# Last batch tile: the pair layer, hidden-layer transposes and second layer reworked into column halves that overlap with evacuation

A Trainium2 kernel in raw Bass, reviewed for correctness before it was run.

## The reference

~~~python
import numpy as np
import jax
import jax.numpy as jnp
def _softmax(x, axis=-1):
    return jax.nn.softmax(x, axis=axis)
def _gelu(x):
    return jax.nn.gelu(x, approximate=True)
def _silu(x):
    return jax.nn.silu(x)
def _sigmoid(x):
    return jax.nn.sigmoid(x)
def _layernorm(x, axis=-1, eps=1e-05):
    m = jnp.mean(x, axis=axis, keepdims=True)
    v = jnp.var(x, axis=axis, keepdims=True)
    return (x - m) / jnp.sqrt(v + eps)
def _scatter_add(tgt, idx, src, axis=0):
    return tgt.at[idx].add(src)
def _segment_sum(src, seg, n):
    return jax.ops.segment_sum(src, seg, n)
kernel_name = 'mk_dlrm_tower_d1_rec_r8_9e8956'
def setup_inputs(seed: int=0):
    np.random.seed(seed)
    _w = jnp.asarray
    def _rec_inputs():
        import jax
        import jax.numpy as jnp
        _tk = jax.random.key(seed)
        dense_ctx = jax.random.normal(jax.random.fold_in(_tk, 190), (512, 16), jnp.float32)
        ids = jnp.stack([jax.random.randint(jax.random.fold_in(_tk, 200 + f), (512,), 0, v, jnp.int32) for f, v in enumerate([1000, 1000, 125000, 1250, 1000, 12500, 1250, 1250, 1000, 12500, 1000, 1250, 1250, 1250, 1000, 1000, 1000, 1000, 12500, 12500, 1000, 1250, 1250, 1250, 12500, 12500, 1000])], axis=1)
        tbl_0 = 0.05 * jax.random.normal(jax.random.fold_in(_tk, 500 + 0), (1000, 128), jnp.float32)
        tbl_1 = 0.05 * jax.random.normal(jax.random.fold_in(_tk, 500 + 1), (1000, 128), jnp.float32)
        tbl_2 = 0.05 * jax.random.normal(jax.random.fold_in(_tk, 500 + 2), (125000, 128), jnp.float32)
        tbl_3 = 0.05 * jax.random.normal(jax.random.fold_in(_tk, 500 + 3), (1250, 128), jnp.float32)
        tbl_4 = 0.05 * jax.random.normal(jax.random.fold_in(_tk, 500 + 4), (1000, 128), jnp.float32)
        tbl_5 = 0.05 * jax.random.normal(jax.random.fold_in(_tk, 500 + 5), (12500, 128), jnp.float32)
        tbl_6 = 0.05 * jax.random.normal(jax.random.fold_in(_tk, 500 + 6), (1250, 128), jnp.float32)
        tbl_7 = 0.05 * jax.random.normal(jax.random.fold_in(_tk, 500 + 7), (1250, 128), jnp.float32)
        tbl_8 = 0.05 * jax.random.normal(jax.random.fold_in(_tk, 500 + 8), (1000, 128), jnp.float32)
        tbl_9 = 0.05 * jax.random.normal(jax.random.fold_in(_tk, 500 + 9), (12500, 128), jnp.float32)
        tbl_10 = 0.05 * jax.random.normal(jax.random.fold_in(_tk, 500 + 10), (1000, 128), jnp.float32)
        tbl_11 = 0.05 * jax.random.normal(jax.random.fold_in(_tk, 500 + 11), (1250, 128), jnp.float32)
        tbl_12 = 0.05 * jax.random.normal(jax.random.fold_in(_tk, 500 + 12), (1250, 128), jnp.float32)
        tbl_13 = 0.05 * jax.random.normal(jax.random.fold_in(_tk, 500 + 13), (1250, 128), jnp.float32)
        tbl_14 = 0.05 * jax.random.normal(jax.random.fold_in(_tk, 500 + 14), (1000, 128), jnp.float32)
        tbl_15 = 0.05 * jax.random.normal(jax.random.fold_in(_tk, 500 + 15), (1000, 128), jnp.float32)
        tbl_16 = 0.05 * jax.random.normal(jax.random.fold_in(_tk, 500 + 16), (1000, 128), jnp.float32)
        tbl_17 = 0.05 * jax.random.normal(jax.random.fold_in(_tk, 500 + 17), (1000, 128), jnp.float32)
        tbl_18 = 0.05 * jax.random.normal(jax.random.fold_in(_tk, 500 + 18), (12500, 128), jnp.float32)
        tbl_19 = 0.05 * jax.random.normal(jax.random.fold_in(_tk, 500 + 19), (12500, 128), jnp.float32)
        tbl_20 = 0.05 * jax.random.normal(jax.random.fold_in(_tk, 500 + 20), (1000, 128), jnp.float32)
        tbl_21 = 0.05 * jax.random.normal(jax.random.fold_in(_tk, 500 + 21), (1250, 128), jnp.float32)
        tbl_22 = 0.05 * jax.random.normal(jax.random.fold_in(_tk, 500 + 22), (1250, 128), jnp.float32)
        tbl_23 = 0.05 * jax.random.normal(jax.random.fold_in(_tk, 500 + 23), (1250, 128), jnp.float32)
        tbl_24 = 0.05 * jax.random.normal(jax.random.fold_in(_tk, 500 + 24), (12500, 128), jnp.float32)
        tbl_25 = 0.05 * jax.random.normal(jax.random.fold_in(_tk, 500 + 25), (12500, 128), jnp.float32)
        tbl_26 = 0.05 * jax.random.normal(jax.random.fold_in(_tk, 500 + 26), (1000, 128), jnp.float32)
        _rk = jax.random.fold_in(_tk, 7)
        W_top1 = 0.0161733 * jax.random.normal(jax.random.fold_in(_tk, 801), (3823, 512), jnp.float32)
        W_top2 = 0.0441942 * jax.random.normal(jax.random.fold_in(_tk, 802), (512, 256), jnp.float32)
        W_top3 = 0.0625 * jax.random.normal(jax.random.fold_in(_tk, 803), (256, 1), jnp.float32)
        b_top1 = jnp.zeros((512,), jnp.float32)
        b_top2 = jnp.zeros((256,), jnp.float32)
        return (dense_ctx, ids, tbl_0, tbl_1, tbl_2, tbl_3, tbl_4, tbl_5, tbl_6, tbl_7, tbl_8, tbl_9, tbl_10, tbl_11, tbl_12, tbl_13, tbl_14, tbl_15, tbl_16, tbl_17, tbl_18, tbl_19, tbl_20, tbl_21, tbl_22, tbl_23, tbl_24, tbl_25, tbl_26, W_top1, b_top1, W_top2, b_top2, W_top3)
    dense_ctx, ids, tbl_0, tbl_1, tbl_2, tbl_3, tbl_4, tbl_5, tbl_6, tbl_7, tbl_8, tbl_9, tbl_10, tbl_11, tbl_12, tbl_13, tbl_14, tbl_15, tbl_16, tbl_17, tbl_18, tbl_19, tbl_20, tbl_21, tbl_22, tbl_23, tbl_24, tbl_25, tbl_26, W_top1, b_top1, W_top2, b_top2, W_top3 = _rec_inputs()
    def _L0_rec_setup():
        import jax, jax.numpy as jnp
        import numpy as np
        NUM_FEATURES = 27
        FEATURE_DIM = 128
        BATCH = 2048
        _TRIU_I, _TRIU_J = np.triu_indices(NUM_FEATURES, k=1)
        key = jax.random.key(seed)
        embeddings = jax.random.normal(key, (BATCH, NUM_FEATURES, FEATURE_DIM), dtype=jnp.float32)
        return {'embeddings': embeddings}
    _L0_rec_all = _L0_rec_setup()
    _L0_rec_in = {k: v for k, v in _L0_rec_all.items() if k in ()}
    del _L0_rec_all
    return {'dense_ctx': dense_ctx, 'ids': ids, 'tbl_0': tbl_0, 'tbl_1': tbl_1, 'tbl_2': tbl_2, 'tbl_3': tbl_3, 'tbl_4': tbl_4, 'tbl_5': tbl_5, 'tbl_6': tbl_6, 'tbl_7': tbl_7, 'tbl_8': tbl_8, 'tbl_9': tbl_9, 'tbl_10': tbl_10, 'tbl_11': tbl_11, 'tbl_12': tbl_12, 'tbl_13': tbl_13, 'tbl_14': tbl_14, 'tbl_15': tbl_15, 'tbl_16': tbl_16, 'tbl_17': tbl_17, 'tbl_18': tbl_18, 'tbl_19': tbl_19, 'tbl_20': tbl_20, 'tbl_21': tbl_21, 'tbl_22': tbl_22, 'tbl_23': tbl_23, 'tbl_24': tbl_24, 'tbl_25': tbl_25, 'tbl_26': tbl_26, 'W_top1': W_top1, 'b_top1': b_top1, 'W_top2': W_top2, 'b_top2': b_top2, 'W_top3': W_top3}
def reference(dense_ctx, ids, tbl_0, tbl_1, tbl_2, tbl_3, tbl_4, tbl_5, tbl_6, tbl_7, tbl_8, tbl_9, tbl_10, tbl_11, tbl_12, tbl_13, tbl_14, tbl_15, tbl_16, tbl_17, tbl_18, tbl_19, tbl_20, tbl_21, tbl_22, tbl_23, tbl_24, tbl_25, tbl_26, W_top1, b_top1, W_top2, b_top2, W_top3):
    import jax
    import jax.numpy as jnp
    def _L0_rec_ref(embeddings):
        import jax, jax.numpy as jnp
        import numpy as np
        NUM_FEATURES = 27
        FEATURE_DIM = 128
        BATCH = 2048
        _TRIU_I, _TRIU_J = np.triu_indices(NUM_FEATURES, k=1)
        B = embeddings.shape[0]
        interactions = jnp.einsum('bfd,bgd->bfg', embeddings, embeddings)
        flat_interactions = interactions[:, _TRIU_I, _TRIU_J]
        flat_embeddings = embeddings.reshape(B, -1)
        return jnp.concatenate([flat_embeddings, flat_interactions], axis=1)
    e = jnp.stack([tbl_0[ids[:, 0]], tbl_1[ids[:, 1]], tbl_2[ids[:, 2]], tbl_3[ids[:, 3]], tbl_4[ids[:, 4]], tbl_5[ids[:, 5]], tbl_6[ids[:, 6]], tbl_7[ids[:, 7]], tbl_8[ids[:, 8]], tbl_9[ids[:, 9]], tbl_10[ids[:, 10]], tbl_11[ids[:, 11]], tbl_12[ids[:, 12]], tbl_13[ids[:, 13]], tbl_14[ids[:, 14]], tbl_15[ids[:, 15]], tbl_16[ids[:, 16]], tbl_17[ids[:, 17]], tbl_18[ids[:, 18]], tbl_19[ids[:, 19]], tbl_20[ids[:, 20]], tbl_21[ids[:, 21]], tbl_22[ids[:, 22]], tbl_23[ids[:, 23]], tbl_24[ids[:, 24]], tbl_25[ids[:, 25]], tbl_26[ids[:, 26]]], axis=1)
    z = _L0_rec_ref(e)
    z = z.reshape(z.shape[0], -1)
    h = jnp.concatenate([z, dense_ctx], axis=1)
    h = jnp.maximum(h @ W_top1 + b_top1, 0.0)
    h = jnp.maximum(h @ W_top2 + b_top2, 0.0)
    y = h @ W_top3
    return y
_drawn_inputs = setup_inputs
def setup_inputs(seed=0):
    import zlib
    import numpy as np
    out = dict(_drawn_inputs(seed))
    spreads = {'b_top1': (0.0, 0.1), 'b_top2': (0.0, 0.1)}
    factors = {}
    for name, (base, spread) in spreads.items():
        noise = np.random.default_rng([zlib.crc32(name.encode()), seed]).standard_normal(out[name].shape)
        drawn = base * np.exp(spread * noise) if base else spread * noise
        out[name] = jnp.asarray(drawn.astype(out[name].dtype))
    for name, factor in factors.items():
        out[name] = (out[name] * factor).astype(out[name].dtype)
    return out
~~~

## The kernel before

This version passed the check below.

~~~python
import concourse.bass as bass
from concourse import mybir
from contextlib import ExitStack
def dlrm_tower(nc, dense_ctx, ids, tables, W_top1, b_top1, W_top2, b_top2, W_top3, y_out):
    f32, f32r, i32 = mybir.dt.float32, mybir.dt.float32r, mybir.dt.int32
    ALU = mybir.AluOpType
    ACT = mybir.ActivationFunctionType
    P = 128
    B, F = ids.shape
    D = tables[0].shape[1]
    CTX = dense_ctx.shape[1]
    H1, H2 = W_top2.shape
    NT = B // P
    QF = 4
    NQ = -(-F // QF)
    RING = 14
    SPG = 4
    ROWS = P // SPG
    NG = P // SPG
    GP = 8
    PG = NG // GP
    FM = F + F % 2
    GM = SPG * FM
    GSTEP = 256
    CI = -(-(F + 1) // 4)
    CTX_AT = 3 * ROWS
    PER_DMA = 2
    STAGE_A, STAGE_Y = 10, 6
    STAGE = STAGE_A + STAGE_Y
    PAIR0 = F * D
    CTX0 = PAIR0 + F * (F - 1) // 2
    HC = H1 // P
    MC = H2 // P
    assert B == NT * P and D == P and CTX < ROWS and H1 == 512 and H2 == 256 and F == 4 * CI - 1 and F <= ROWS
    assert STAGE_Y * H1 <= NG * GM
    def pair_row(f):
        return PAIR0 + f * (F - 1) - f * (f - 1) // 2
    def place(f):
        return divmod(f, CI)
    def quad_features(q):
        return range(QF * q, min(QF * q + QF, F))
    ctx = ExitStack()
    with ctx:
        sizes = [("w_hi", F * H1), ("w_lo", F * H1), ("e", 2 * P * ROWS), ("wp", 2 * CI * H1), ("x", 2 * CI * P),
                 ("y", NG * GM), ("stage_a", STAGE_A * H1), ("w2", HC * H2), ("rows", RING * D), ("ident", P),
                 ("ids_sb", NT * F), ("ctx_sb", NT * CTX), ("b2", 8), ("w3", 8)]
        home, end = {}, -(-nc.sbuf_base // 32) * 32
        for name, n in sizes:
            home[name] = end
            end += -(-4 * n // 32) * 32
        def sb(name, shape, dt, at=None):
            return nc.alloc_sbuf_tensor_at(name, shape, dt, offset=home[name] if at is None else at)
        def sem(name):
            return ctx.enter_context(nc.semaphore(name))
        w_hi = sb("w_hi", [P, F, H1], f32r)
        w_lo = sb("w_lo", [P, F, H1], f32r)
        e = sb("e", [P, 2, P, ROWS], f32r)
        wp = sb("wp", [P, 2, CI, H1], f32r)
        w_pairs = sb("w_pairs", [P, CI, H1], f32, at=home["wp"] + 4 * CI * H1)
        x = sb("x", [P, 2, CI, P], f32r)
        x_hi, x_lo = x[:, 0, :, :], x[:, 1, :, :]
        y = sb("y", [P, NG * GM], f32)
        y_groups = y[:, :].rearrange("p (g m) -> p g m", m=GM)
        h1 = y[:, 0:H1]
        stage_y = y[:, 0:STAGE_Y * H1].rearrange("p (s n) -> p s n", n=H1)
        stage_a = sb("stage_a", [P, STAGE_A * H1], f32)
        x_full = stage_a[:, 0:CI * P].rearrange("p (c b) -> p c b", c=CI)
        h1T = stage_a[:, 2 * H1:3 * H1].rearrange("p (c b) -> p c b", c=HC)
        h2T = stage_a[:, 3 * H1:3 * H1 + MC * P].rearrange("p (m b) -> p m b", m=MC)
        y_row = stage_a[0:1, 4 * H1:4 * H1 + P]
        stage_s = stage_a[:, :].rearrange("p (s n) -> p s n", n=H1)
        w2 = sb("w2", [P, HC, H2], f32)
        rows = sb("rows", [P, RING, D], f32)
        ident = sb("ident", [P, P], f32)
        ids_sb = sb("ids_sb", [P, NT, F], i32)
        ctx_sb = sb("ctx_sb", [P, NT, CTX], f32)
        b2 = sb("b2", [P, MC], f32)
        w3 = sb("w3", [P, MC], f32)
        h1_ps = [ctx.enter_context(nc.psum_tensor(f"h1_ps{i}", [P, H1], f32)) for i in range(2)]
        tp_ps = [ctx.enter_context(nc.psum_tensor(f"tp_ps{i}", [P, QF, P], f32)) for i in range(2)]
        gram_ps = ctx.enter_context(nc.psum_tensor("gram_ps", [P, 4 * 512], f32))
        w_ps = [gram_ps[:, 512 * i:512 * i + H1] for i in range(4)]
        h1T_ps = [gram_ps[:, 512 * i:512 * i + HC // 2 * P] for i in range(2)]
        def h2T_ps(t, m):
            bank = m + 2 * (t == NT - 2)
            return gram_ps[:, 512 * bank:512 * bank + P]
        def y_ps(t):
            return h1_ps[t % 2][0:1, 0:P] if t == NT - 2 else gram_ps[0:1, 512 * MC:512 * MC + P]
        ids0_loaded = sem("ids0_loaded")
        ids_loaded = sem("ids_loaded")
        ctx_loaded = sem("ctx_loaded")
        ident_zeroed = sem("ident_zeroed")
        ident_ready = sem("ident_ready")
        pads_ready = sem("pads_ready")
        rows_landed = [sem(f"rows_landed{i}") for i in range(RING)]
        w_landed = [sem(f"w_landed{i}") for i in range(STAGE // PER_DMA)]
        pairs_zeroed = sem("pairs_zeroed")
        pairs_loaded = sem("pairs_loaded")
        w_hi_ready = sem("w_hi_ready")
        w_lo_ready = sem("w_lo_ready")
        w_copied = sem("w_copied")
        small_loaded = sem("small_loaded")
        transposed = sem("transposed")
        e_hi_ready = sem("e_hi_ready")
        e_lo_ready = sem("e_lo_ready")
        gram_done = sem("gram_done")
        e_used = sem("e_used")
        half_a_ready = sem("half_a_ready")
        y_sum_ready = sem("y_sum_ready")
        x_zeroed = sem("x_zeroed")
        x_act_moved = sem("x_act_moved")
        x_dve_moved = sem("x_dve_moved")
        x_pool_moved = sem("x_pool_moved")
        x_hi_ready = sem("x_hi_ready")
        x_lo_ready = sem("x_lo_ready")
        wp_hi_ready = sem("wp_hi_ready")
        wp_lo_ready = sem("wp_lo_ready")
        h1_done = sem("h1_done")
        h1_ready = sem("h1_ready")
        h1_transposed = sem("h1_transposed")
        h1T_dve_ready = sem("h1T_dve_ready")
        h1T_act_ready = sem("h1T_act_ready")
        h2_done = sem("h2_done")
        h2_act_ready = sem("h2_act_ready")
        h2_dve_ready = sem("h2_dve_ready")
        y_done = sem("y_done")
        y_ready = sem("y_ready")
        y_stored = sem("y_stored")
        def features(part, f0, f1):
            return e[:, part, :, f0:f1].rearrange("p b f -> p f b")
        def stage(c, n=1):
            s = c % STAGE
            return stage_s[:, s:s + n, :] if s < STAGE_A else stage_y[:, s - STAGE_A:s - STAGE_A + n, :]
        def w_sem(c):
            return w_landed[c % STAGE // PER_DMA]
        def w_count(c):
            return 16 * (c // STAGE + 1)
        def gram_view(part, b):
            banks = gram_ps[:, part % 2 * PG * GSTEP:(part % 2 + 1) * PG * GSTEP]
            return banks.rearrange("p (g m) -> p g m", m=GSTEP)[:, :, b * GM:(b + 1) * GM]
        def moves(half, s):
            gs = slice(half * NG // 2, (half + 1) * NG // 2)
            for q in range(4):
                n = min(CI, F - CI * q)
                to = x_full[ROWS * q:ROWS * q + F, 0:n, :].rearrange("p c (g s) -> p c g s", s=SPG)
                at = s * FM + CI * q
                yield to[:, :, gs, s], y_groups[ROWS * s:ROWS * s + F, gs, at:at + n].rearrange("p g c -> p c g")
        def pair_weight_loads():
            for f in range(F - 1):
                q, c = place(f)
                yield w_pairs[ROWS * q + f + 1:ROWS * q + F, c, :], W_top1[pair_row(f):pair_row(f) + F - 1 - f, :]
            for q in range(4):
                f = 0
                while f < min(CI * (q + 1), F) - 1:
                    g0, g1 = max(CI * q, f + 1), min(CI * (q + 1), F)
                    c = place(g0)[1]
                    at = pair_row(f) + g0 - f - 1
                    if f + 1 < g0 and f + 2 < CI * q + 1:
                        step = pair_row(f + 1) - pair_row(f) - 1
                        src = W_top1[at:at + 2 * step, :].rearrange("(a c) n -> a c n", a=2)[:, 0:g1 - g0, :]
                        yield w_pairs[ROWS * q + f:ROWS * q + f + 2, c:c + g1 - g0, :], src
                        f += 2
                    else:
                        src = W_top1[at:at + g1 - g0, :].rearrange("(a c) n -> a c n", a=1)
                        yield w_pairs[ROWS * q + f:ROWS * q + f + 1, c:c + g1 - g0, :], src
                        f += 1
            yield w_pairs[CTX_AT:CTX_AT + CTX, CI - 1, :], W_top1[CTX0:CTX0 + CTX, :]
            yield w_pairs[CTX_AT + CTX:CTX_AT + CTX + 1, CI - 1, :], b_top1.rearrange("(a n) -> a n", a=1)
        X_RUNS = [(P, 0, 3), (P, 3, CI - 1), (CTX_AT, CI - 1, CI)]
        NR = len(X_RUNS)
        def run_of(part, run):
            partitions, c0, c1 = run
            return part[0:partitions, c0:c1, :]
        N_PAIR_LOADS = len(list(pair_weight_loads()))
        block = ctx.enter_context(nc.Block())
        @block.sync
        def _(sp):
            ids_v = ids.rearrange("(t p) f -> p t f", p=P)
            sp.dma_start(ids_sb[:, 0, :], ids_v[:, 0, :]).then_inc(ids0_loaded, 16)
            for c in range(0, F, PER_DMA):
                n = min(PER_DMA, F - c)
                if c >= STAGE:
                    sp.wait_ge(w_lo_ready, c + n - STAGE)
                if c >= 6:
                    sp.wait_ge(rows_landed[(c - 6) % RING], 16 * ((c - 6) // RING + 1))
                sp.dma_start(stage(c, n),
                             W_top1[c * D:(c + n) * D, :].rearrange("(c p) n -> p c n", p=P)).then_inc(w_sem(c), 16)
                if c == 0:
                    sp.dma_start(ids_sb[:, 1:NT, :], ids_v[:, 1:NT, :]).then_inc(ids_loaded, 16)
                    sp.dma_start(ctx_sb[:, :, :], dense_ctx.rearrange("(t p) f -> p t f", p=P)).then_inc(ctx_loaded, 16)
            sp.wait_ge(pairs_zeroed, 1)
            for dst, src in pair_weight_loads():
                sp.dma_start(dst, src).then_inc(pairs_loaded, 16)
            sp.dma_start(w2[:, :, :], W_top2.rearrange("(c p) n -> p c n", p=P)).then_inc(small_loaded, 16)
            sp.dma_start(b2[:, :], b_top2.rearrange("(m p) -> p m", p=P),
                         allow_slow_non_contiguous=True).then_inc(small_loaded, 16)
            sp.dma_start(w3[:, :], W_top3.rearrange("(m p) o -> p (m o)", p=P),
                         allow_slow_non_contiguous=True).then_inc(small_loaded, 16)
            for t in range(NT):
                sp.wait_ge(y_ready, t + 1)
                sp.dma_start(y_out[t * P:(t + 1) * P, :].rearrange("p o -> o p"), y_row).then_inc(y_stored, 16)
            sp.wait_ge(y_stored, 16 * NT)
        @block.gpsimd
        def _(pool):
            nc.gpsimd.memset(ident[:, :], 0.0).then_inc(ident_zeroed, 1)
            pool.wait_ge(ident_zeroed, 1)
            nc.gpsimd.affine_select(out=ident[:, :], in_=ident[:, :], compare_op=ALU.not_equal, fill=1.0,
                                    base=0, pattern=[[-1, P]], channel_multiplier=1).then_inc(ident_ready, 1)
            for k in range(NT * NQ):
                t, q = divmod(k, NQ)
                if k == 0:
                    pool.wait_ge(ids0_loaded, 16)
                if k == NQ:
                    pool.wait_ge(ids_loaded, 16)
                for f in quad_features(q):
                    n = t * F + f
                    if n >= RING:
                        old_t, old_f = divmod(n - RING, F)
                        pool.wait_ge(transposed, old_t * NQ + old_f // QF + 1)
                    nc.gpsimd.indirect_dma_start(
                        rows[:, n % RING, :], None, tables[f],
                        bass.IndirectOffsetOnAxis(ids_sb[:, t, f:f + 1], 0)).then_inc(rows_landed[n % RING], 16)
            for half in range(2):
                pool.wait_ge(y_sum_ready, GP * (NT - 1) + GP // 2 * (half + 1))
                if half == 0:
                    pool.wait_ge(x_lo_ready, NR * (NT - 1))
                for dst, src in moves(half, 1):
                    last = nc.gpsimd.tensor_copy(dst, src)
            last.then_inc(x_pool_moved, 1)
        @block.scalar
        def _(act):
            def split_w(c):
                act.wait_ge(w_sem(c), w_count(c))
                last = nc.scalar.activation(w_hi[:, c, :], stage(c)[:, 0, :], ACT.Copy)
                if c % 2 == 0:
                    if c >= 4:
                        act.wait_ge(w_lo_ready, c - 3)
                    last = nc.scalar.activation(w_ps[c % 4], stage(c)[:, 0, :], ACT.Copy)
                last.then_inc(w_hi_ready, 1)
            def split_e(t, q):
                k = t * NQ + q
                fs = quad_features(q)
                if t >= 1:
                    act.wait_ge(e_used, NQ * (t - 1) + q + 1)
                if t >= 1 and q == 0:
                    act.wait_ge(gram_done, GP * t)
                act.wait_ge(transposed, k + 1)
                last = nc.scalar.activation(features(0, fs[0], fs[-1] + 1), tp_ps[k % 2][:, 0:len(fs), :], ACT.Copy)
                if q == NQ - 1:
                    if t == 0:
                        act.wait_ge(pads_ready, 3)
                    else:
                        act.wait_ge(h1_done, t)
                    last = nc.scalar.activation(x_hi[CTX_AT:CTX_AT + CTX, CI - 1, :],
                                                tp_ps[k % 2][0:CTX, QF - 1, :], ACT.Copy)
                last.then_inc(e_hi_ready, 1)
            def half_a(t, part):
                act.wait_ge(gram_done, GP * t + part + 1)
                if part == 0 and t == 0:
                    act.wait_ge(w_lo_ready, F)
                if part == 0 and t >= 1:
                    act.wait_ge(h1_transposed, 2 * t)
                nc.scalar.activation(y_groups[:, part * PG:(part + 1) * PG, :], gram_view(part, 0), ACT.Copy,
                                     scale=0.5).then_inc(half_a_ready, 1)
            def move_x(t, half, s):
                act.wait_ge(y_sum_ready, GP * t + GP // 2 * (half + 1))
                if t == 0:
                    act.wait_ge(x_zeroed, 1)
                if t >= 1:
                    act.wait_ge(x_lo_ready, NR * t)
                for dst, src in moves(half, s):
                    last = nc.scalar.activation(dst, src, ACT.Copy)
                if half == 1 and s == (0 if t == NT - 1 else 1):
                    last.then_inc(x_act_moved, 1)
            def split_x(t):
                act.wait_ge(x_act_moved, t + 1)
                if t == NT - 1:
                    act.wait_ge(x_pool_moved, 1)
                act.wait_ge(x_dve_moved, t + 1)
                if t >= 1:
                    act.wait_ge(h1_done, t)
                for run in X_RUNS:
                    nc.scalar.activation(run_of(x_hi, run), run_of(x_full, run), ACT.Copy).then_inc(x_hi_ready, 1)
            def split_wp():
                act.wait_ge(pairs_loaded, 16 * N_PAIR_LOADS)
                for c in range(CI):
                    nc.scalar.activation(wp[:, 0, c, :], w_pairs[:, c, :], ACT.Copy).then_inc(wp_hi_ready, 1)
            def relu_h1(t):
                act.wait_ge(h1_done, t + 1)
                for half in range(2):
                    cols = slice(half * H1 // 2, (half + 1) * H1 // 2)
                    nc.scalar.activation(h1[:, cols], h1_ps[t % 2][:, cols], ACT.Relu).then_inc(h1_ready, 1)
            def copy_h1T(t):
                act.wait_ge(h1_transposed, 2 * t + 2)
                nc.scalar.activation(h1T[:, HC // 2:HC, :].rearrange("p c b -> p (c b)"), h1T_ps[1],
                                     ACT.Copy).then_inc(h1T_act_ready, 1)
            def relu_h2(t):
                act.wait_ge(h2_done, MC * t + 1)
                nc.scalar.activation(h2T[:, 0, :], h2T_ps(t, 0), ACT.Relu, bias=b2[:, 0:1]).then_inc(h2_act_ready, 1)
            def sums(t, first, end):
                for part in range(first, end):
                    half_a(t, part)
            for q in range(NQ):
                for c in quad_features(q):
                    split_w(c)
                split_e(0, q)
            for t in range(1, NT):
                u = t - 1
                sums(u, 0, 5)
                move_x(u, 0, 0)
                sums(u, 5, 6)
                move_x(u, 0, 1)
                sums(u, 6, GP)
                split_e(t, 0)
                if u >= 1:
                    relu_h2(u - 1)
                split_e(t, 1)
                move_x(u, 1, 0)
                split_e(t, 2)
                move_x(u, 1, 1)
                split_x(u)
                split_e(t, 3)
                if t == 1:
                    split_wp()
                split_e(t, 4)
                split_e(t, 5)
                relu_h1(u)
                if t < NT - 1:
                    split_e(t, 6)
                    copy_h1T(u)
                else:
                    split_e(t, 6)
                    copy_h1T(u)
                    relu_h2(u)
            u = NT - 1
            sums(u, 0, 5)
            move_x(u, 0, 0)
            sums(u, 5, 8)
            move_x(u, 1, 0)
            split_x(u)
            relu_h1(u)
            copy_h1T(u)
            relu_h2(u)
        @block.vector
        def _(dve):
            def split_w(c):
                if c % 2 == 1:
                    dve.wait_ge(w_sem(c), w_count(c))
                    if c >= 4:
                        dve.wait_ge(w_lo_ready, c - 3)
                    nc.vector.tensor_copy(w_ps[c % 4], stage(c)[:, 0, :]).then_inc(w_copied, 1)
                    dve.wait_ge(w_copied, c // 2 + 1)
                dve.wait_ge(w_hi_ready, c + 1)
                nc.vector.tensor_tensor(w_lo[:, c, :], w_ps[c % 4], w_hi[:, c, :],
                                        ALU.subtract).then_inc(w_lo_ready, 1)
            def split_e(t, q):
                k = t * NQ + q
                fs = quad_features(q)
                dve.wait_ge(e_hi_ready, k + 1)
                last = nc.vector.tensor_tensor(features(1, fs[0], fs[-1] + 1), tp_ps[k % 2][:, 0:len(fs), :],
                                               features(0, fs[0], fs[-1] + 1), ALU.subtract)
                if q == NQ - 1:
                    last = nc.vector.tensor_tensor(x_lo[CTX_AT:CTX_AT + CTX, CI - 1, :],
                                                   tp_ps[k % 2][0:CTX, QF - 1, :],
                                                   x_hi[CTX_AT:CTX_AT + CTX, CI - 1, :], ALU.subtract)
                last.then_inc(e_lo_ready, 1)
            def add_b(t, part):
                dve.wait_ge(half_a_ready, GP * t + part + 1)
                sums = y_groups[:, part * PG:(part + 1) * PG, :]
                nc.vector.tensor_tensor(sums, sums, gram_view(part, 1), ALU.add).then_inc(y_sum_ready, 1)
            def move_x(t, half, s):
                dve.wait_ge(y_sum_ready, GP * t + GP // 2 * (half + 1))
                dve.wait_ge(x_zeroed, 1)
                if t >= 1:
                    dve.wait_ge(x_lo_ready, NR * t)
                for dst, src in moves(half, s):
                    last = nc.vector.tensor_copy(dst, src)
                if half == 1 and s == 3:
                    last.then_inc(x_dve_moved, 1)
            def split_x(t):
                for i, run in enumerate(X_RUNS):
                    dve.wait_ge(x_hi_ready, NR * t + i + 1)
                    nc.vector.tensor_tensor(run_of(x_lo, run), run_of(x_full, run), run_of(x_hi, run),
                                            ALU.subtract).then_inc(x_lo_ready, 1)
            def split_wp():
                for c in range(CI):
                    dve.wait_ge(wp_hi_ready, c + 1)
                    nc.vector.tensor_tensor(wp[:, 1, c, :], w_pairs[:, c, :], wp[:, 0, c, :],
                                            ALU.subtract).then_inc(wp_lo_ready, 1)
            def copy_h1T(t):
                dve.wait_ge(h1_transposed, 2 * t + 1)
                nc.vector.tensor_copy(h1T[:, 0:HC // 2, :].rearrange("p c b -> p (c b)"),
                                      h1T_ps[0]).then_inc(h1T_dve_ready, 1)
            def relu_h2(t):
                dve.wait_ge(h2_done, MC * t + 2)
                nc.vector.tensor_scalar(h2T[:, 1, :], h2T_ps(t, 1), b2[:, 1:2], 0.0, ALU.add,
                                        ALU.max).then_inc(h2_dve_ready, 1)
            def copy_y(t):
                dve.wait_ge(y_done, t + 1)
                if t >= 1:
                    dve.wait_ge(y_stored, 16 * t)
                nc.vector.tensor_copy(y_row, y_ps(t)).then_inc(y_ready, 1)
            def sums(t, first, end):
                for part in range(first, end):
                    add_b(t, part)
            nc.vector.memset(w_pairs[:, :, :], 0.0).then_inc(pairs_zeroed, 1)
            nc.vector.memset(x_hi[CTX_AT:P, CI - 1, :].bitcast(f32), 1.0).then_inc(pads_ready, 1)
            nc.vector.memset(x_lo[CTX_AT:P, CI - 1, :].bitcast(f32), 0.0).then_inc(pads_ready, 1)
            nc.vector.memset(e[:, :, :, F:ROWS].bitcast(f32), 0.0).then_inc(pads_ready, 1)
            for q in range(NQ):
                for c in quad_features(q):
                    split_w(c)
                split_e(0, q)
            dve.wait_ge(w_lo_ready, F)
            nc.vector.memset(x_full, 0.0).then_inc(x_zeroed, 1)
            for t in range(1, NT):
                u = t - 1
                sums(u, 0, 5)
                move_x(u, 0, 2)
                sums(u, 5, 6)
                move_x(u, 0, 3)
                sums(u, 6, GP)
                split_e(t, 0)
                if u >= 1:
                    relu_h2(u - 1)
                split_e(t, 1)
                if u >= 1:
                    copy_y(u - 1)
                move_x(u, 1, 2)
                split_e(t, 2)
                move_x(u, 1, 3)
                split_x(u)
                split_e(t, 3)
                if t == 1:
                    split_wp()
                split_e(t, 4)
                split_e(t, 5)
                if t < NT - 1:
                    split_e(t, 6)
                    copy_h1T(u)
                else:
                    copy_h1T(u)
                    split_e(t, 6)
                    relu_h2(u)
            u = NT - 1
            sums(u, 0, 2)
            copy_y(u - 1)
            sums(u, 2, 5)
            move_x(u, 0, 2)
            sums(u, 5, 6)
            move_x(u, 0, 3)
            sums(u, 6, 8)
            move_x(u, 1, 2)
            move_x(u, 1, 3)
            split_x(u)
            copy_h1T(u)
            relu_h2(u)
            copy_y(u)
        @block.tensor
        def _(pe):
            def transpose(t, f):
                q, i = divmod(f, QF)
                k = t * NQ + q
                n = t * F + f
                if n == 0:
                    pe.wait_ge(ident_ready, 1)
                if k >= 2 and i == 0:
                    pe.wait_ge(e_lo_ready, k - 1)
                pe.wait_ge(rows_landed[n % RING], 16 * (n // RING + 1))
                last = nc.tensor.transpose(tp_ps[k % 2][:, i, :], rows[:, n % RING, :], ident[:, :])
                if f == F - 1:
                    if t == 0:
                        pe.wait_ge(ctx_loaded, 16)
                    last = nc.tensor.transpose(tp_ps[k % 2][0:CTX, QF - 1, :], ctx_sb[:, t, :], ident[:, :])
                if i == QF - 1 or f == F - 1:
                    last.then_inc(transposed, 1)
            def transposes(t, q):
                for f in quad_features(q):
                    transpose(t, f)
            def embeddings_h1(t, first, end):
                for f in range(first, end):
                    if f == 0 and t >= 2:
                        pe.wait_ge(h1_ready, 2 * (t - 1))
                    if f % QF == 0:
                        pe.wait_ge(e_lo_ready, t * NQ + f // QF + 1)
                    if t == 0:
                        pe.wait_ge(w_lo_ready, f + 1)
                    out, hi, lo = h1_ps[t % 2][:, :], features(0, f, f + 1)[:, 0, :], features(1, f, f + 1)[:, 0, :]
                    nc.tensor.matmul(out, hi, w_hi[:, f, :], start=f == 0, stop=False)
                    nc.tensor.matmul(out, hi, w_lo[:, f, :], start=False, stop=False)
                    last = nc.tensor.matmul(out, lo, w_hi[:, f, :], start=False, stop=False)
                    if f % QF == QF - 1 or f == F - 1:
                        last.then_inc(e_used, 1)
            def gram(t, part):
                if part == 0:
                    pe.wait_ge(e_lo_ready, (t + 1) * NQ)
                    if t == 0:
                        pe.wait_ge(pads_ready, 3)
                        pe.wait_ge(w_lo_ready, F)
                    if t >= 1:
                        pe.wait_ge(h1T_dve_ready, t)
                        pe.wait_ge(h1T_act_ready, t)
                if part == 0 and t >= 2:
                    pe.wait_ge(h2_act_ready, t - 1)
                    pe.wait_ge(h2_dve_ready, t - 1)
                if part == 1 and t >= 2:
                    pe.wait_ge(y_ready, t - 1)
                if part == 1 and t == NT - 1:
                    pe.wait_ge(h2_act_ready, t)
                    pe.wait_ge(h2_dve_ready, t)
                if part >= 2:
                    pe.wait_ge(y_sum_ready, GP * t + part - 1)
                for g in range(PG):
                    b = SPG * (part * PG + g)
                    at = (part % 2 * PG + g) * GSTEP
                    pair = e[:, :, b:b + SPG, :]
                    last = nc.tensor.matmul(gram_ps[:, at:at + 2 * GM],
                                            pair[:, 0, :, :].rearrange("p s f -> p (s f)"),
                                            pair[:, :, :, 0:FM], start=True, stop=True)
                last.then_inc(gram_done, 1)
            def pairs_h1(t, first=0, end=CI):
                for c in range(first, end):
                    for i, (_, start, _) in enumerate(X_RUNS):
                        if c == start:
                            pe.wait_ge(x_lo_ready, NR * t + i + 1)
                    if t == 0:
                        pe.wait_ge(wp_lo_ready, c + 1)
                    out = h1_ps[t % 2][:, :]
                    nc.tensor.matmul(out, x_hi[:, c, :], wp[:, 0, c, :], start=False, stop=False)
                    nc.tensor.matmul(out, x_hi[:, c, :], wp[:, 1, c, :], start=False, stop=False)
                    last = nc.tensor.matmul(out, x_lo[:, c, :], wp[:, 0, c, :], start=False, stop=c == CI - 1)
                if end == CI:
                    last.then_inc(h1_done, 1)
            def transpose_h1(t):
                for half in range(2):
                    pe.wait_ge(h1_ready, 2 * t + half + 1)
                    for i in range(HC // 2):
                        c = half * HC // 2 + i
                        last = nc.tensor.transpose(h1T_ps[half][:, i * P:(i + 1) * P], h1[:, c * P:(c + 1) * P],
                                                   ident[:, :])
                    last.then_inc(h1_transposed, 1)
            def layer2(t):
                if t == 0:
                    pe.wait_ge(small_loaded, 48)
                for m in range(MC):
                    for c in range(HC):
                        if m == 0 and c == 0:
                            pe.wait_ge(h1T_dve_ready, t + 1)
                        if m == 0 and c == HC // 2:
                            pe.wait_ge(h1T_act_ready, t + 1)
                        if t + 2 < NT and c == 0:
                            pe.wait_ge(y_sum_ready, GP * (t + 2) - 1)
                        if t == NT - 2 and c == 0:
                            pe.wait_ge(y_ready, t)
                        last = nc.tensor.matmul(h2T_ps(t, m), w2[:, c, m * P:(m + 1) * P], h1T[:, c, :],
                                                start=c == 0, stop=c == HC - 1)
                    last.then_inc(h2_done, 1)
            def layer3(t):
                if t + 2 < NT:
                    pe.wait_ge(y_sum_ready, GP * (t + 2))
                pe.wait_ge(h2_act_ready, t + 1)
                nc.tensor.matmul(y_ps(t), w3[:, 0:1], h2T[:, 0, :], start=True, stop=False)
                pe.wait_ge(h2_dve_ready, t + 1)
                nc.tensor.matmul(y_ps(t), w3[:, 1:2], h2T[:, 1, :], start=False, stop=True).then_inc(y_done, 1)
            def grams(t):
                gram(t, 0)
                gram(t, 1)
                embeddings_h1(t, 20, 21)
                gram(t, 2)
                embeddings_h1(t, 21, 22)
                gram(t, 3)
                embeddings_h1(t, 22, 23)
                gram(t, 4)
                embeddings_h1(t, 23, 24)
                transposes(t + 1, 0)
                gram(t, 5)
                embeddings_h1(t, 24, 25)
                gram(t, 6)
                embeddings_h1(t, 25, 26)
                gram(t, 7)
                embeddings_h1(t, 26, 27)
            for f in range(F):
                transpose(0, f)
                if f >= 6:
                    embeddings_h1(0, f - 6, f - 5)
            for u in range(NT - 1):
                t = u + 1
                if u == 0:
                    gram(u, 0)
                    gram(u, 1)
                    embeddings_h1(u, 21, 22)
                    gram(u, 2)
                    gram(u, 3)
                    embeddings_h1(u, 22, 23)
                    gram(u, 4)
                    transposes(t, 0)
                    gram(u, 5)
                    embeddings_h1(u, 23, 24)
                    gram(u, 6)
                    gram(u, 7)
                    transposes(t, 1)
                    embeddings_h1(u, 24, 27)
                else:
                    grams(u)
                    transposes(t, 1)
                    layer2(u - 1)
                transposes(t, 2)
                embeddings_h1(t, 0, 4)
                if u >= 1:
                    layer3(u - 1)
                transposes(t, 3)
                embeddings_h1(t, 4, 8)
                transposes(t, 4)
                embeddings_h1(t, 8, 12)
                if t >= 2:
                    pairs_h1(u, 0, 3)
                transposes(t, 5)
                if t >= 2:
                    pairs_h1(u, 3)
                embeddings_h1(t, 12, 13)
                if t == 1:
                    embeddings_h1(t, 13, 16)
                    pairs_h1(u)
                    transposes(t, 6)
                    embeddings_h1(t, 16, 20)
                    transpose_h1(u)
                elif t < NT - 1:
                    embeddings_h1(t, 13, 16)
                    transposes(t, 6)
                    transpose_h1(u)
                    embeddings_h1(t, 16, 20)
            u = NT - 1
            transposes(u, 6)
            transpose_h1(u - 1)
            embeddings_h1(u, 13, 14)
            layer2(u - 1)
            gram(u, 0)
            gram(u, 1)
            layer3(u - 1)
            embeddings_h1(u, 14, 15)
            gram(u, 2)
            embeddings_h1(u, 15, 16)
            gram(u, 3)
            embeddings_h1(u, 16, 17)
            gram(u, 4)
            embeddings_h1(u, 17, 18)
            gram(u, 5)
            embeddings_h1(u, 18, 19)
            gram(u, 6)
            embeddings_h1(u, 19, 20)
            gram(u, 7)
            embeddings_h1(u, 20, 27)
            pairs_h1(u)
            transpose_h1(u)
            layer2(u)
            layer3(u)
_TABLES = [f"tbl_{f}" for f in range(27)]
_INS = ["dense_ctx", "ids"] + _TABLES + ["W_top1", "b_top1", "W_top2", "b_top2", "W_top3"]
def kernel(**inputs):
    import numpy as _np
    import concourse.bacc as _bacc
    from concourse import mybir as _mybir
    from concourse.bass_utils import run_bass_kernel_spmd as _run
    nc = _bacc.Bacc("TRN2", target_bir_lowering=False, num_devices=1, dynamic_dma_scratch_size=2048)
    arrays, aps = {}, {}
    for name in _INS:
        a = _np.ascontiguousarray(inputs[name])
        arrays[f"in_{name}"] = a
        aps[name] = nc.dram_tensor(f"in_{name}", a.shape, _mybir.dt.from_np(a.dtype), kind="ExternalInput").ap()
    y = nc.dram_tensor("out_y", (aps["ids"].shape[0], 1), _mybir.dt.from_np(_np.dtype("float32")),
                       kind="ExternalOutput").ap()
    dlrm_tower(nc, aps["dense_ctx"], aps["ids"], [aps[n] for n in _TABLES], aps["W_top1"], aps["b_top1"],
               aps["W_top2"], aps["b_top2"], aps["W_top3"], y)
    return _run(nc, [arrays], core_ids=[0]).results[0]["out_y"]
~~~

## The change

The tail of the last batch tile has nothing left to hide behind, so the change breaks its serial chain of pair matmuls, ReLU, transposes and second layer into two column halves. Half 0 of the first hidden layer is finished first, so ScalarE can apply ReLU to it and VectorE can copy its transpose while TensorE still works on half 1. The second layer is likewise split over its contraction chunks, so that chunks 0 and 1 run before the second half of the hidden layer is transposed. `h1_done` gains one extra increment on the last tile to release the second ReLU half.

~~~diff
--- before.py
+++ after.py
@@ -287,8 +287,10 @@
                     nc.scalar.activation(wp[:, 0, c, :], w_pairs[:, c, :], ACT.Copy).then_inc(wp_hi_ready, 1)
             def relu_h1(t):
                 act.wait_ge(h1_done, t + 1)
                 for half in range(2):
+                    if t == NT - 1 and half == 1:
+                        act.wait_ge(h1_done, NT + 1)
                     cols = slice(half * H1 // 2, (half + 1) * H1 // 2)
                     nc.scalar.activation(h1[:, cols], h1_ps[t % 2][:, cols], ACT.Relu).then_inc(h1_ready, 1)
             def copy_h1T(t):
                 act.wait_ge(h1_transposed, 2 * t + 2)
@@ -530,16 +532,40 @@
                     nc.tensor.matmul(out, x_hi[:, c, :], wp[:, 1, c, :], start=False, stop=False)
                     last = nc.tensor.matmul(out, x_lo[:, c, :], wp[:, 0, c, :], start=False, stop=c == CI - 1)
                 if end == CI:
                     last.then_inc(h1_done, 1)
+            def pairs_h1_columns(t, half, first, end):
+                cols = slice(half * H1 // 2, (half + 1) * H1 // 2)
+                out = h1_ps[t % 2][:, cols]
+                for c in range(first, end):
+                    if half == 0:
+                        for i, (_, start, _) in enumerate(X_RUNS):
+                            if c == start:
+                                pe.wait_ge(x_lo_ready, NR * t + i + 1)
+                    nc.tensor.matmul(out, x_hi[:, c, :], wp[:, 0, c, cols], start=False, stop=False)
+                    nc.tensor.matmul(out, x_hi[:, c, :], wp[:, 1, c, cols], start=False, stop=False)
+                    last = nc.tensor.matmul(out, x_lo[:, c, :], wp[:, 0, c, cols], start=False,
+                                            stop=half == 1 and c == CI - 1)
+                if end == CI:
+                    last.then_inc(h1_done, 1)
+            def transpose_h1_half(t, half):
+                pe.wait_ge(h1_ready, 2 * t + half + 1)
+                for i in range(HC // 2):
+                    c = half * HC // 2 + i
+                    last = nc.tensor.transpose(h1T_ps[half][:, i * P:(i + 1) * P], h1[:, c * P:(c + 1) * P],
+                                               ident[:, :])
+                last.then_inc(h1_transposed, 1)
             def transpose_h1(t):
-                for half in range(2):
-                    pe.wait_ge(h1_ready, 2 * t + half + 1)
-                    for i in range(HC // 2):
-                        c = half * HC // 2 + i
-                        last = nc.tensor.transpose(h1T_ps[half][:, i * P:(i + 1) * P], h1[:, c * P:(c + 1) * P],
-                                                   ident[:, :])
-                    last.then_inc(h1_transposed, 1)
+                transpose_h1_half(t, 0)
+                transpose_h1_half(t, 1)
+            def layer2_half(t, half):
+                pe.wait_ge(h1T_act_ready if half else h1T_dve_ready, t + 1)
+                for m in range(MC):
+                    for c in range(half * HC // 2, (half + 1) * HC // 2):
+                        last = nc.tensor.matmul(h2T_ps(t, m), w2[:, c, m * P:(m + 1) * P], h1T[:, c, :],
+                                                start=c == 0, stop=c == HC - 1)
+                    if half == 1:
+                        last.then_inc(h2_done, 1)
             def layer2(t):
                 if t == 0:
                     pe.wait_ge(small_loaded, 48)
                 for m in range(MC):
@@ -649,11 +675,15 @@
             gram(u, 6)
             embeddings_h1(u, 19, 20)
             gram(u, 7)
             embeddings_h1(u, 20, 27)
-            pairs_h1(u)
-            transpose_h1(u)
-            layer2(u)
+            pairs_h1_columns(u, 0, 0, CI)
+            pairs_h1_columns(u, 1, 0, 5)
+            transpose_h1_half(u, 0)
+            pairs_h1_columns(u, 1, 5, CI)
+            layer2_half(u, 0)
+            transpose_h1_half(u, 1)
+            layer2_half(u, 1)
             layer3(u)
 _TABLES = [f"tbl_{f}" for f in range(27)]
 _INS = ["dense_ctx", "ids"] + _TABLES + ["W_top1", "b_top1", "W_top2", "b_top2", "W_top3"]
 def kernel(**inputs):
~~~

## The check

The check is the build for the chip, then a run in the instruction-level simulator with its race detector on. The run must end, and the outputs must be finite and agree with the reference within bounds. The ways it can end:

A. it passes
B. a data race: two accesses to the same memory (SBUF, PSUM or DRAM) that nothing orders, a PSUM bank conflict among them
C. a semaphore race: a wait that different increments can meet, or an increment or clear that is not ordered with a wait and can change what the wait sees
D. deadlock or hang: instructions wait on each other for ever, whether the build finds the cycle, the simulator stops, or the run times out
E. NaN or inf turns up in an output or on the way
F. wrong values: finite, but they differ from the reference by more than the check allows
G. a read of memory that was never written or still holds another tile's data, or an access out of bounds
H. the build refuses the kernel: no space, an operand or instruction that the hardware rules do not allow, or a check of the builder such as low-precision accumulation
I. the chip stops the program with an error

## The review, before the run

Constants: NT=4, CI=7, HC=4, MC=2, H1=512. Only u=3 takes the new path. `transpose_h1` for earlier tiles is the same code refactored.

**`h1_ps[1]`, least trust.** The tensor is `[P, H1]` f32, which is 2 KiB per partition and exactly one PSUM bank. `pairs_h1_columns(u, 0, 0, CI)` ends with `last.then_inc(h1_done, 1)`, taking `h1_done` to 4. That releases ScalarE's `relu_h1(3)` half 0, which reads `h1_ps[1][:, 0:256]`.

TensorE does not stop there. It goes straight into `pairs_h1_columns(u, 1, 0, 5)`, 15 matmuls into `h1_ps[1][:, 256:512]`. Its first wait afterwards is `pe.wait_ge(h1_ready, 2 * t + half + 1)` = 7, placed behind those 15 matmuls.

Half 1 waits on no semaphore at all, because the `x_lo_ready` waits sit under `if half == 0`. So a ScalarE read and TensorE writes touch one bank, on all 128 partitions, with nothing between them. The columns are disjoint, but the Trainium skill's PSUM page states the collision rule per bank and quadrant, not per address.

The overlap is certain. A ReLU of 256 columns takes a few hundred ns, and 15 matmuls of 256 columns take longer. The earlier version kept engines apart by bank in several places: `h1T_ps` in two banks, the `h2T_ps` bank choice, the `y_ps` switch, and `gram` alternating bank pairs.

The new wait `act.wait_ge(h1_done, NT + 1)` protects only the second ReLU half.

**Banks 0 and 1 of `gram_ps`, a second fault.**
- `h2T_ps(3, m)` gives `bank = m`, so m=1 lives in bank 1, columns 0:128. `h1T_ps[1]` is bank 1, columns 0:256.
- `layer2_half(u, 0)` leaves the c=0,1 partial sum of m=1 there. `transpose_h1_half(u, 1)` then overwrites those columns.
- `layer2_half(u, 1)` continues with `start=c == 0` false, so it does not restart the sum. The c=0,1 contribution is lost.
- These are TensorE matmul and transpose writes in program order, so a race detector has no complaint. On the chip the numbers would be finite and wrong for the last 128 output rows.
- Bank 0 is sound: m=0 starts after `h1T_dve_ready` reaches 4, and nothing overwrites it before c=2,3.

This comes later in time than the first conflict.

**Semaphore counts.**
- `h1_done`: 1, 2, 3 for earlier tiles, then 4 and 5. All increments come from TensorE in order. Waits of 4 and 5 are met, and other waits are at most 3.
- `h1_ready`: 6 before the tail, then 7 and 8. The transposes wait for 7 and 8.
- `h1_transposed`: 7 releases VectorE's copy, and 8 releases ScalarE's copy.
- `h1T_dve_ready` and `h1T_act_ready` reach 4, as `layer2_half` expects.
- `h2_done` rises only when half is 1, to 7 and 8, as both `relu_h2(3)` waits expect.

**Deadlock.** The 7 comes from ReLU half 0, which needs only `h1_done` 4. The 8 needs 5, and TensorE issues that before waiting for 8. There is no cycle.

**SBUF.** `h1` aliases `y`. Half 0 passes all three `x_lo_ready` waits, which follow every move out of `y`. `x_hi`, `x_lo` and `wp` are stable by half 1. `h1T` lies at columns 1024:1536 of `stage_a`, beyond `x_full`'s 896. `small_loaded` was awaited in `layer2(0)`.

**Accumulation and shapes.** The h1 bank was opened by `start=f == 0` over all 512 columns, and the half-width matmuls use `start=False`, so the bits stay set. Half 0 is read before any `stop=True`; hardware permits a synchronised mid-group read, and whether the simulator does is not settled here. The slices `wp[:, 0, c, cols]` match the 256-column output. There are no new unwritten reads and no new storage.

The bank conflict is the earliest failure. If the detector compared only columns, the overwritten partial sum would still be a fault.

A 1%, B 78%, C 1%, D 1%, E 1%, F 15%, G 1%, H 1%, I 1%.

Forecast: B

## The result

The version failed with a data race.

~~~text
PsumBankConflict: PSUM bank conflict (core 0): Activation READ(h1_ps1) and the earlier PE WRITE(h1_ps1) both use PSUM bank 1, partitions 0-31, and nothing orders them: the earlier instruction is PE instruction #693 and engine Activation is only synchronized with PE instructions through #690. Two engines may not access one 2048-byte PSUM bank within the same 32-partition quadrant at the same time, reads included and whether or not their bytes overlap (here partitions 0-127 on PE and 0-127 on Activation): the bank is one single-ported RAM per partition and the hardware does not arbitrate. On trn2 the NEFF runs to completion and NRT reports TRAINIUM_NC_ERROR_TYPE_PSUM_COLLISION (NRT_EXEC_COMPLETED_WITH_ERR, code 1004), a colliding read can return corrupted data and a colliding Activation or DVE write is mostly dropped; measured for every pairing of a PE write, an Activation read or write and a DVE read or write in one block, clean across quadrants and across banks. Order the two with a semaphore wait, or put them on different banks. (neuron-cc's scheduler fences such pairs, in a pass concourse does not run; Tile serializes the accesses to each PSUM bank.)
Prior Instruction I-2394 :  PE Matmult out=[dt.float32@h1_ps1_set+256:[[512, 128], [1, 256]]] in=[dt.float32r@wp_52_set+256:[[7168, 128], [1, 256]], dt.float32r@x_54_set+896:[[1792, 128], [1, 128]]] start_tensor_calc=False stop_tensor_calc=False tile_size=(128, 128) tile_position=(0, 0) 
Current Instruction I-1001 : ACT Activation wait:S[h1_done]>=4 out=[dt.float32@y_55_set:[[3584, 128], [1, 256]]] in=[dt.float32@h1_ps1_set:[[512, 128], [1, 256]], 0, 1, 0] func=ActivationFunctionType.Relu  update:S[h1_ready]++1
~~~

## The repair

A later version passed the same check. Against the failing version:

~~~diff
--- before.py
+++ after.py
@@ -79,13 +79,17 @@
         h1_ps = [ctx.enter_context(nc.psum_tensor(f"h1_ps{i}", [P, H1], f32)) for i in range(2)]
         tp_ps = [ctx.enter_context(nc.psum_tensor(f"tp_ps{i}", [P, QF, P], f32)) for i in range(2)]
         gram_ps = ctx.enter_context(nc.psum_tensor("gram_ps", [P, 4 * 512], f32))
+        h1_pairs_ps = tp_ps[0][:, 0:2, :].rearrange("p q b -> p (q b)")
         w_ps = [gram_ps[:, 512 * i:512 * i + H1] for i in range(4)]
         h1T_ps = [gram_ps[:, 512 * i:512 * i + HC // 2 * P] for i in range(2)]
         def h2T_ps(t, m):
-            bank = m + 2 * (t == NT - 2)
+            bank = m + 2 * (t >= NT - 2)
             return gram_ps[:, 512 * bank:512 * bank + P]
         def y_ps(t):
-            return h1_ps[t % 2][0:1, 0:P] if t == NT - 2 else gram_ps[0:1, 512 * MC:512 * MC + P]
+            if t == NT - 2:
+                return h1_ps[t % 2][0:1, 0:P]
+            bank = 0 if t == NT - 1 else MC
+            return gram_ps[0:1, 512 * bank:512 * bank + P]
         ids0_loaded = sem("ids0_loaded")
         ids_loaded = sem("ids_loaded")
         ctx_loaded = sem("ctx_loaded")
@@ -117,6 +121,7 @@
         wp_lo_ready = sem("wp_lo_ready")
         h1_done = sem("h1_done")
         h1_ready = sem("h1_ready")
+        h1_half_ready = sem("h1_half_ready")
         h1_transposed = sem("h1_transposed")
         h1T_dve_ready = sem("h1T_dve_ready")
         h1T_act_ready = sem("h1T_act_ready")
@@ -287,15 +292,13 @@
                     nc.scalar.activation(wp[:, 0, c, :], w_pairs[:, c, :], ACT.Copy).then_inc(wp_hi_ready, 1)
             def relu_h1(t):
                 act.wait_ge(h1_done, t + 1)
-                for half in range(2):
-                    if t == NT - 1 and half == 1:
-                        act.wait_ge(h1_done, NT + 1)
+                for half in range(1 if t == NT - 1 else 2):
                     cols = slice(half * H1 // 2, (half + 1) * H1 // 2)
                     nc.scalar.activation(h1[:, cols], h1_ps[t % 2][:, cols], ACT.Relu).then_inc(h1_ready, 1)
             def copy_h1T(t):
                 act.wait_ge(h1_transposed, 2 * t + 2)
                 nc.scalar.activation(h1T[:, HC // 2:HC, :].rearrange("p c b -> p (c b)"), h1T_ps[1],
-                                     ACT.Copy).then_inc(h1T_act_ready, 1)
+                                     ACT.Relu if t == NT - 1 else ACT.Copy).then_inc(h1T_act_ready, 1)
             def relu_h2(t):
                 act.wait_ge(h2_done, MC * t + 1)
                 nc.scalar.activation(h2T[:, 0, :], h2T_ps(t, 0), ACT.Relu, bias=b2[:, 0:1]).then_inc(h2_act_ready, 1)
@@ -393,6 +396,14 @@
                 dve.wait_ge(h1_transposed, 2 * t + 1)
                 nc.vector.tensor_copy(h1T[:, 0:HC // 2, :].rearrange("p c b -> p (c b)"),
                                       h1T_ps[0]).then_inc(h1T_dve_ready, 1)
+            def copy_h1(t):
+                dve.wait_ge(h1_ready, 2 * t + 1)
+                nc.vector.tensor_copy(h1[:, H1 // 2:], h1_ps[t % 2][:, H1 // 2:]).then_inc(h1_half_ready, 1)
+            def add_h1(t):
+                dve.wait_ge(h1_done, t + 2)
+                dve.wait_ge(h1_half_ready, 1)
+                nc.vector.tensor_tensor(h1[:, H1 // 2:], h1_pairs_ps, h1[:, H1 // 2:],
+                                        ALU.add).then_inc(h1_ready, 1)
             def relu_h2(t):
                 dve.wait_ge(h2_done, MC * t + 2)
                 nc.vector.tensor_scalar(h2T[:, 1, :], h2T_ps(t, 1), b2[:, 1:2], 0.0, ALU.add,
@@ -455,7 +466,9 @@
             move_x(u, 1, 2)
             move_x(u, 1, 3)
             split_x(u)
+            copy_h1(u)
             copy_h1T(u)
+            add_h1(u)
             relu_h2(u)
             copy_y(u)
         @block.tensor
@@ -535,16 +548,16 @@
                     last.then_inc(h1_done, 1)
             def pairs_h1_columns(t, half, first, end):
                 cols = slice(half * H1 // 2, (half + 1) * H1 // 2)
-                out = h1_ps[t % 2][:, cols]
+                out = h1_pairs_ps if half else h1_ps[t % 2][:, cols]
                 for c in range(first, end):
                     if half == 0:
                         for i, (_, start, _) in enumerate(X_RUNS):
                             if c == start:
                                 pe.wait_ge(x_lo_ready, NR * t + i + 1)
-                    nc.tensor.matmul(out, x_hi[:, c, :], wp[:, 0, c, cols], start=False, stop=False)
+                    nc.tensor.matmul(out, x_hi[:, c, :], wp[:, 0, c, cols], start=half == 1 and c == 0, stop=False)
                     nc.tensor.matmul(out, x_hi[:, c, :], wp[:, 1, c, cols], start=False, stop=False)
                     last = nc.tensor.matmul(out, x_lo[:, c, :], wp[:, 0, c, cols], start=False,
-                                            stop=half == 1 and c == CI - 1)
+                                            stop=c == CI - 1)
                 if end == CI:
                     last.then_inc(h1_done, 1)
             def transpose_h1_half(t, half):
~~~

## Which parts matter

Each of these was run through the same check:

- only the part of the repair at lines 82 to 82 (from `w_ps = [gram_ps[:, 512 * i:512 * i + H1] for i in range(4)]`) of the failing version: failed with a data race, as before
- only the part of the repair at lines 85 to 120 (from `bank = m + 2 * (t == NT - 2)`) of the failing version: failed with a data race, as before
- only the part of the repair at lines 290 to 292 (from `for half in range(2):`) of the failing version: failed with a data race, as before
- the repair without its part at lines 290 to 292 (from `for half in range(2):`) of the failing version: failed with a data race ("PsumBankConflict: PSUM bank conflict (core 0): Activation READ(h1_ps1) and the earlier DVE READ(h1_ps1) both use PSUM bank 1, partitions 0-31, and nothing orders them: the earlier instruction is DVE instruction #202 and engine Activation is only synchronized with DVE instructions through #201. Two engines may not access one 2048-byte PSUM bank within the same 32-partition quadrant at the same time, reads included and whether or not their bytes overlap (here partitions 0-127 on DVE and 0-127 on Activation): the bank is one single-ported RAM per partition ")
- the repair without its part at lines 458 to 459 (from `copy_h1T(u)`) of the failing version: deadlocked ("DeadlockException: Deadlock detected! / simulate(): machine quiescent with 36 timeline(s) still parked — deadlock: /   core 0 I-1003: parked on SemWait { wait: SyncWait { sync_type: semaphore, id: 152, ant_name: Some("h1_transposed"), wait_mode: sem_ge_imm, wait_value: Some(8), wait_reg: None }, receive_overhead_ns: 8 }")
- the repair without its part at lines 538 to 547 (from `out = h1_ps[t % 2][:, cols]`) of the failing version: failed with a data race, as before

## Why

**The fault.** On the last tile, u = 3, the first hidden layer accumulates in `h1_ps[3 % 2]`. This tensor is `[P, H1]` f32: 512 columns of 4 bytes, exactly one 2048-byte bank. The change splits it by column, so both halves stay in that bank.

TensorE runs `pairs_h1_columns(u, 0, 0, CI)`, whose last matmul raises `h1_done` to 4. It goes on at once to `pairs_h1_columns(u, 1, 0, 5)`. Half 1 waits for nothing, since the `x_lo_ready` waits sit under `if half == 0`, and `out = h1_ps[t % 2][:, cols]` is columns 256:512. TensorE's next wait, for `h1_ready` 7, comes only after those 15 matmuls.

ScalarE's `relu_h1(3)` waits for `h1_done` 4 and then reads columns 0:256. Nothing orders that read with those 15 writes.

The message fits. The reader has `wait:S[h1_done]>=4` and is synchronized through PE #690. The writer, #693, reads `x_54_set+896` (CI*P = 896, so `x_lo` chunk 0) and `wp_52_set+256`. That is the third matmul of half 1, chunk 0. Counting back one number per matmul, #690 is half 0's final matmul. The added `act.wait_ge(h1_done, NT + 1)` guards only the second ReLU half.

**What the repair does.**
- It sends half 1's pair sums to `h1_pairs_ps`, an alias of part of `tp_ps[0]`, with `out = h1_pairs_ps if half else h1_ps[t % 2][:, cols]`. A fresh group opens there at chunk 0. TensorE no longer writes the bank that ScalarE reads. By reading, this removes the reported conflict. Without lines 538 to 547 the race returns as before, and the alias alone (line 82) changes nothing. The two together without the rest were not run.
- `h1_ps[1][:, 256:]` then holds only the embedding sum. `copy_h1` moves it to SBUF after `h1_ready` 7, so after ScalarE's read. `add_h1` adds the pair sum after `h1_done` 5 and raises `h1_ready` to 8. The ReLU of that half moves into `copy_h1T`.
- ScalarE must give up its second half. Without lines 290 to 292 its half 1 read and VectorE's `copy_h1` read share the bank unordered, which is the read-against-read conflict shown. That part alone leaves the original race, whose reader is half 0.
- The calls at 458 to 459 are needed for progress. In TensorE's order, `transpose_h1_half(u, 0)` and `layer2_half(u, 0)` come first, then `transpose_h1_half(u, 1)` with its wait for `h1_ready` 8. In ScalarE's order, `relu_h1(3)` raises only 7, then `copy_h1T(3)` waits for `h1_transposed` 8. Without `add_h1`, nobody posts the 8 that TensorE needs. TensorE never posts its own 8, and ScalarE parks on `h1_transposed`, as printed.

**What is separate.** Lines 85 to 120 alone left the race. They declare `h1_half_ready`, which the new VectorE steps need, and move the last tile's `h2T_ps` to banks 2 and 3. By reading, that move mends another defect. In the failing version `h2T_ps(3, 1)` is bank 1, columns 0:128. `transpose_h1_half(u, 1)` overwrites its half-finished sum there, and the second half continues without a restart. No run isolates this (not run), nor whether the new `y_ps` bank was required. The `stop` edit was dropped only with its whole part.

A smaller way to remove the reported conflict is a TensorE wait for `h1_ready` 7 before half 1 begins. That gives up the overlap of the first ReLU half with half 1 and leaves the second-layer overwrite (not run).

## On a chip

Yes, where the accesses overlap in time, which is likely because TensorE continues straight after the increment. The Trainium skill page "PSUM — Partial Sum Buffer" reports that a TensorE write and a ScalarE read in one bank and quadrant raise `PSUM_COLLISION`, even on disjoint columns, with status 1004 and mostly wrong data for the reader. The tool message gives the same error and status and says that a colliding read can return corrupted data; no chip run of this kernel is shown.

## The review in hindsight

The review was right. The deciding step was to set "exactly one PSUM bank" beside the first wait TensorE meets after raising `h1_done` to 4: "Its first wait afterwards is `pe.wait_ge(h1_ready, 2 * t + half + 1)` = 7, placed behind those 15 matmuls." It then applied the rule per bank and quadrant rather than per column, and saw that the new `h1_done` wait guards only the second ReLU half.

One sentence is stronger than its support: "The overlap is certain" rests on durations that were not worked out. The forecast did not need it, because the check objects to the missing order.

The second finding, the overwritten partial sum in bank 1, is sound as reading and agrees with the repair's move of `h2T_ps`. No run shown reached it, so it stays unconfirmed by execution. Placing it after the bank conflict in time was right.

## What to carry to other kernels

When an accumulator is split by columns so that one engine can drain a part while TensorE fills the rest, check whether the parts share a PSUM bank; disjoint columns do not separate the engines. After each increment that releases a PSUM reader, follow the writer to its next wait that orders it behind that reader and list every bank it touches on the way. Treat two readers of one bank and quadrant on different engines as a pair to be ordered as well: the partial repair that kept ScalarE's second half failed on a read against a read.
